# A change to a kernel

A Trainium2 kernel in raw Bass. Each change is traced through the code before it is run; then its result is given, and at the end why.

## The inputs

The reference program's inputs, by name, type and shape:

~~~text
L0_attn_X: float32 [32, 256, 128]
L0_attn_Wq: float32 [128, 1024]
L0_attn_bq: float32 [1024]
L0_attn_Wk: float32 [128, 1024]
L0_attn_Wv: float32 [128, 1024]
L0_attn_Wproj: float32 [1024, 128]
L0_attn_bproj: float32 [128]
L0_attn_Wr: float32 [128, 160]
L0_attn_br: float32 [160]
L0_attn_b_nd: float32 [10, 128]
L0_ffn_router_w: float32 [8, 128]
L0_ffn_w1: float32 [8, 512, 128]
L0_ffn_b1: float32 [8, 512]
L0_ffn_w2: float32 [8, 128, 512]
L0_ffn_b2: float32 [8, 128]
~~~

## The kernel

This version passes the check below. Parts that the changes do not touch are left out, as marked.

~~~python
from contextlib import ExitStack
import concourse.bass as bass
from concourse import mybir
ALU = mybir.AluOpType
ACT = mybir.ActivationFunctionType
AX_X = mybir.AxisListType.X
F32 = mybir.dt.float32
F32R = mybir.dt.float32r
U32 = mybir.dt.uint32
I32 = mybir.dt.int32
P = 128
BANK = 512
# ... lines 13 to 22 left out
def build(nc, X, Wq, bq, Wk, Wv, Wproj, bproj, Wr, br, b_nd, router_w, w1, b1, w2, b2, out):
    B, T, E = X.shape
    NB, WIN = b_nd.shape
    H = Wr.shape[1] // NB
    DQ = Wq.shape[1] // H
    NX, FF, _ = w1.shape
    TILES = B * T // P
    PAIRS = H // 2
    QUADS = H // 4
    FC = FF // P
    BLOCKS = B * T // BANK
    PER = BANK // P
    TOP = 2
    ROWS = BANK // 2
    RT = ROWS // P
    STEPS = B * T // ROWS
    PLACES = (TOP * B * T - NX) // ROWS + NX
    SURE = TOP * B * T // ROWS
    HALF = B // 2 + 2
    GROUPS = H // PER
# ... lines 43 to 52 left out
    with ctx:
        top = [((nc.sbuf_base + 31) // 32) * 32]
# ... lines 55 to 69 left out
        basis = sb("basis", [RS, BANK], F32R)
# ... lines 71 to 75 left out
        place = sb("place", [P, TILES, TOP], U32)
        wtop = sb("wtop", [P, TILES, TOP])
        owner = sb("owner", [1, PLACES + 1], U32)
# ... lines 79 to 83 left out
        extra = sb("extra", [P, H, 2 * P])
        top[0] = extra_at
        w2_raw = sb("w2_raw", [P, NX, FF])
        val_at = top[0]
        val = sb("val", [P, 2, H * DQ])
        rT0 = sb("rT0", [RS, GROUPS // 2, 2, T], F32R)
        probT_at = top[0]
        probT = sb("probT", [P, 4, 3 * P])
        low_at = top[0]
        low = sb("low", [P, LB, 2])
        total = sb("total", [P, PB, 2])
        inv = sb("inv", [P, PB, 2])
        qk_at = top[0]
        qk = sb("qk", [P, 2, 2, T])
        prob_at = top[0]
        prob = sb("prob", [P, PB, 2 * P])
        xq = sb("xq", [P, T])
        xq_hi = sb("xq_hi", [P, 2, T], F32R)
        xq_lo = sb("xq_lo", [P, 2, T], F32R)
        upto = sb("upto", [P, P])
        keep = sb("keep", [P, 3 * P])
        between = top[0]
        gst = sb("gst", [P, 4, BANK])
        logit_at = top[0]
        logit = sb("logit", [P, LB, 2 * P])
        r_raw = sb("r_raw", [RP, BANK])
        r_hi = sb("r_hi", [RP, BANK], F32R)
        r_lo = sb("r_lo", [RP, BANK], F32R)
        rT1 = sb("rT1", [RS, GROUPS // 2, 2, T], F32R)
        headT_at = top[0]
        headT = sb("headT", [P, 2, T])
        xrow_at = top[0]
        xrow = sb("xrow", [P, XR, PER, E])
        between_end = top[0]
        rT = (rT0, rT1)
        yget_at = top[0]
        yget = sb("yget", [P, 2, PER, TOP, E])
        top[0] += 64
        weights_at = top[0]
        w2b = sb("w2b", [P, WEIGHTS, ROW2])
        placed = sb("placed", [P, ROWS_AHEAD, RT, E])
        w1b = sb("w1b", [P, 2, 2 * FF], F32R)
# ... lines 126 to 132 stand in the diff
        hid = sb("hid", [P, 2, FC, ROWS])
        top[0] = xrow_at
        yrow = sb("yrow", [P, 2, RT, E])
        assert top[0] <= between_end, (top[0], between_end)
        top[0] = yget_at
        w1raw = sb("w1raw", [P, WEIGHTS, RAW1])
        xb_hi0 = sb("xb_hi0", [P, ROWS], F32R)
        xb_lo0 = sb("xb_lo0", [P, ROWS], F32R)
        xb_hi, xb_lo = (xb_hi0, xb_hi1), (xb_lo0, xb_lo1)
        assert top[0] <= weights_at
        top[0] = yget_at
        w_raw = sb("w_raw", [P, 2, FF])
        lgT_at = top[0]
        w_turned = sb("w_turned", [P, 2, FF])
        assert top[0] <= weights_at
        top[0] = lgT_at
        lgT = sb("lgT", [P, BANK])
        top[0] = weights_at + 4 * 2 * ROW2
        w2t = sb("w2t", [P, NX, FF])
        assert top[0] <= nc.sbuf_usable_end
        top[0] = weights_at
        lg = sb("lg", [P, TILES, NX])
        ones = sb("ones", [P, P])
        lower = sb("lower", [P, P])
        zero = sb("zero", [P, P])
        bproj_bc = sb("bproj_bc", [P, E])
        b1T = sb("b1T", [P, NX * FC])
        rank = sb("rank", [P, NX])
        numi = sb("numi", [P, PLACES], I32)
        assert top[0] <= weights_at + 4 * 2 * ROW2
        lg2 = sb("lg2", [P, TILES, NX])
        one2 = sb("one2", [P, TILES, NX])
        one1 = sb("one1", [P, TILES, NX])
        scan = [sb(f"scan{n}", [P, TILES, NX]) for n in range(2)]
        chosen = sb("chosen", [P, TILES, NX])
        m1 = sb("m1", [P, TILES])
        m2 = sb("m2", [P, TILES])
        r1 = sb("r1", [P, TILES])
        ex = sb("ex", [P, TILES])
        den = sb("den", [P, TILES])
        tally = sb("tally", [P, NX])
        counts = sb("counts", [P, 2, NX])
# ... lines 175 to 179 left out
        owner_f = sb("owner_f", [1, PLACES])
        num = sb("num", [P, PLACES])
        steps = sb("steps", [P, STEPS])
        assert top[0] <= nc.sbuf_usable_end
        top[0] = xrow_at
        past = sb("past", [1, PLACES, NX])
        top[0] = prob_at
        wqk_r = sb("wqk_r", [P, 2, H * DQ])
        top[0] = qk_at
        wv_r = sb("wv_r", [P, H * DQ])
        top[0] = val_at
# ... lines 191 to 197 left out
        top[0] = probT_at
        xn = sb("xn", [P, 3, PER, P])
        assert top[0] <= low_at
        top[0] = logit_at
# ... lines 202 to 204 left out
        top[0] = headT_at
# ... lines 206 to 218 left out
        ps = ctx.enter_context(nc.psum_tensor("ps", [P, 8, BANK], F32))
        ROW = 2 * P
        skew = nc.dram_tensor("skew", [2 * H * P * ROW], F32)
        x_place = nc.dram_tensor("x_place", [PLACES * ROWS + ROWS, E], F32)
        y_place = nc.dram_tensor("y_place", [PLACES * ROWS, E], F32)
# ... lines 224 to 295 left out
        added = sem("added")
# ... lines 297 to 305 left out
        g_made = [sem(f"g_made{u}") for u in range(2 * GROUPS)]
# ... lines 307 to 318 left out
        skew_out = [sem(f"skew_out{n}") for n in range(2)]
        skew_in = [sem(f"skew_in{u}") for u in range(2 * GROUPS)]
        logit_made = sem("logit_made")
        prob_made = sem("prob_made")
        inv_made = sem("inv_made")
        norm_made = sem("norm_made")
        pT_psum = sem("pT_psum")
        pT_made = sem("pT_made")
        head_psum = sem("head_psum")
        head_made = sem("head_made")
        out_psum = sem("out_psum")
        attn_added = sem("attn_added")
        out_done = sem("out_done")
        XT_BANK, LGT_BANK, LG_BANK, W2_BANK, BASIS_BANK = (4, 6), 2, 3, (0, 1), 5
        H_BANK, Y_BANK, XB_BANK = (0, 1, 2, 3), (4, 5), (7, 6)
        S_BANK, PT_BANK, KEY_BANK, HEAD_BANK, MISC_BANK = ((0, 1), (2, 3)), 4, 5, 6, 7
        Q_MEAN_BANK, K_MEAN_BANK, V_MEAN_BANK, WR_MEAN_BANK = (0, 1), (2, 3), (0, 1), 7
        UNITS = [(0, 0, "v", 0, 0, 0), (0, 1, "g", 2, 1, 0), (0, 2, "r", 0, 0, 1), (0, 3, "g", 3, 0, 0),
                 (1, 0, "v", 0, 1, 0), (1, 1, "g", 3, 1, 0),
                 (2, 0, "v", 1, 0, 0), (2, 1, "g", 0, 0, 1), (2, 3, "g", 0, 1, 1),
                 (3, 0, "v", 1, 1, 0), (3, 1, "g", 1, 0, 1), (3, 2, "g", 1, 1, 1), (3, 3, "g", 2, 0, 1)]
        START = [(kind, k, t, 0) for _, _, kind, k, t, ahead in UNITS if ahead]
        POSITIONS_OWN = [(g, t) for _, _, kind, g, t, ahead in UNITS if kind == "g" and not ahead]
        POSITIONS_DVE = [(g, t) for _, place, kind, g, t, _ in UNITS if kind == "g" and place == 1]
        POSITIONS_AHEAD = [(g, t) for _, _, kind, g, t, ahead in UNITS if kind == "g" and ahead]
        LAG = 2
        COUNT_AT = 2
        TURN_AT = {4 * i + d: 2 * i + (d == 2) for i in range(NX // 2) for d in (1, 2)}
        ALL, UNIT_AT, TURN_UNIT = list(START), {}, []
        for i in range(B):
            for d, place_at, kind, k, t, ahead in UNITS:
                if ahead and i + 1 == B:
                    continue
                UNIT_AT.setdefault((4 * i + d, place_at), []).append(len(ALL))
                ALL.append((kind, k, t, i + ahead))
                if (d, place_at) == (1, 1) and i == COUNT_AT:
                    UNIT_AT[4 * i + d, 2] = [len(ALL)]
                    ALL.append(("c", 0, 0, i))
                if (d, place_at) in ((1, 1), (2, 1)) and 4 * i + d in TURN_AT:
                    UNIT_AT[4 * i + d, 4 - d] = [len(ALL)]
                    TURN_UNIT.append(len(ALL))
                    ALL.append(("w", TURN_AT[4 * i + d], 0, i))
        DS = 4 * B
        MOVES = (1, 3, 3, 3)
# ... lines 363 to 374 stand in the diff
            kind, k, t, seq = ALL[n]
            if kind == "v":
                engine.wait_ge(val_made, 4 * seq + (2 * k + t + 1))
            elif kind == "r":
                engine.wait_ge(r_copied, seq + 1)
            elif kind == "g":
                engine.wait_ge(g_made[2 * k + t], seq + 1)
            elif kind == "w":
                engine.wait_ge(w_made, k + 1)
            else:
                engine.wait_ge(counts_taken, 1)
        block = ctx.enter_context(nc.Block())
        @block.sync
        def _(sp):
            x_v = X.rearrange("b (u p) e -> p (b u) e", p=P)
            def load_x(q):
                sp.dma_start(acc[:, 16 * q:16 * q + 16, :], x_v[:, 16 * q:16 * q + 16, :]).then_inc(x_in[q], 16)
            sp.dma_start(rw_r[:, :], router_w).then_inc(small_in, 16)
            sp.dma_start(b_r[:, :], b_nd).then_inc(small_in, 16)
            sp.dma_start(b1_r[:, :], b1.rearrange("e (c f) -> (e c) f", c=FC)).then_inc(small_in, 16)
            load_x(0)
            sp.dma_start(br_row[:, :], br.partition_broadcast(1)).then_inc(wr_in, 16)
            sp.dma_start(wr_r[:, :], Wr).then_inc(wr_in, 16)
            load_x(1)
            sp.dma_start(bq_row[:, :], bq.partition_broadcast(1)).then_inc(wq_in, 16)
            sp.dma_start(wqk_r[:, 0, :], Wq).then_inc(wq_in, 16)
            load_x(2)
            load_x(3)
            sp.dma_start(wqk_r[:, 1, :], Wk).then_inc(wk_in, 16)
            sp.dma_start(wv_r[:, :], Wv).then_inc(wv_in, 16)
            sp.wait_ge(fill_made, 1)
            sp.dma_start(skew_rows(0, 0, H, P, P, ROW),
                         fill[:, :].unsqueeze(1).broadcast_to([P, H, P])).then_inc(filled, 16)
            def write_unit(i, g, t):
                sp.wait_ge(g_made[2 * g + t], i + 1)
                wait_from(sp, skew_in[2 * g + t], i * 16)
                src = gst[:, 2 * (g % 2) + t, :].rearrange("p (h j) -> p h j", h=PER)
                sp.dma_start(skew_rows(t, PER * g, PER, 0, P, ROW), src).then_inc(skew_out[t], 16)
                if t == 1:
                    sp.dma_start(skew_rows(t, PER * g, PER, P, P, ROW), src).then_inc(skew_out[t], 16)
            def read_unit(i, g, t):
                sp.wait_ge(skew_out[t], (i * GROUPS + g + 1) * 16 * (t + 1))
# ... lines 417 to 423 left out
                        read_unit(i, *units[n - 1])
                read_unit(i, *units[-1])
            def spread_weights(seq):
                par = seq % 2
                sp.wait_ge(r_low, seq + 1)
                for u in range(2 * GROUPS):
                    wait_from(sp, g_made[u], seq - 1)
                for s, part in enumerate((r_hi, r_hi, r_lo)):
                    for a in range(2):
                        sp.dma_start(rT[par][s * PER * NB:(s + 1) * PER * NB, :, a, :].bitcast(F32),
                                     part[a * PER * NB:(a + 1) * PER * NB, :].bitcast(F32).rearrange("p (k q) -> p k q", q=T)
                                     ).then_inc(r_in[par], 16)
            out_v = out.rearrange("b (u p) e -> p (b u) e", p=P)
            def store(n):
                sp.wait_ge(added, 2 * TOP * (n + 1))
                sp.wait_ge(attn_added, QUADS * (2 * n + 2))
                sp.dma_start(out_v[:, PER * n:PER * n + PER, :], acc[:, PER * n:PER * n + PER, :]).then_inc(out_done, 16)
            zeros = zero[:, :].unsqueeze(1).broadcast_to([P, RT, E])
            zero_v = x_place[:, :].rearrange("(n p r) e -> n p r e", p=P, r=RT)
            def zero_block(n):
                sp.dma_start(zero_v[n, :, :, :], zeros).then_inc(zeroed, 16)
            def zero_pads(experts_of):
                sp.wait_ge(owner_made, 1)
                for e in experts_of:
                    row = sp.value_load(pad_row[0:1, e:e + 1], min_val=0, max_val=PLACES * ROWS)
                    sp.dma_start(x_place[bass.ds(row, ROWS), :].rearrange("(p r) e -> p r e", r=RT), zeros).then_inc(zeroed, 16)
            def fetch_rows(n):
                wait_from(sp, spread[n % XR], n // XR * 128)
                sp.dma_start(xrow[:, n % XR, :, :], x_v[:, PER * n:PER * n + PER, :]).then_inc(xrow_in[n % XR], 16)
            def load_turn(e):
                if e >= 2:
                    sp.wait_ge(misc_psum, TURN_UNIT[e - 2] + 1)
                sp.dma_start(w_raw[:, e % 2, :].rearrange("f (c h) -> f c h", c=FC),
                             w1[e, :, :].rearrange("(c f) h -> f c h", c=FC)).then_inc(w_in[e % 2], 16)
            def store_turn(e):
                sp.wait_ge(w_made, e + 1)
                sp.dma_start(w1_d[e, :, 0:FF], w_turned[:, e % 2, :]).then_inc(w_out[e % 2], 16)
            def others(q):
                if q - 1 in TURN_AT:
                    store_turn(TURN_AT[q - 1])
                    if TURN_AT[q - 1] + 2 < NX:
                        load_turn(TURN_AT[q - 1] + 2)
# ... lines 466 to 473 stand in the diff
                    if block_at[n] + 4 == q:
                        store(n)
            def sequence(i, more=True):
                others(4 * i)
                write_unit(i, *POSITIONS_OWN[0])
                write_unit(i, *POSITIONS_OWN[1])
                if more:
                    spread_weights(i + 1)
                read_unit(i, *POSITIONS_OWN[0])
                read_unit(i, *POSITIONS_OWN[1])
                others(4 * i + 1)
                if i == HALF - 1:
                    first_rows(1)
                positions(i, POSITIONS_OWN[2:])
                others(4 * i + 2)
                if i == HALF - 1:
                    first_rows(2)
                if more:
                    positions(i + 1, POSITIONS_AHEAD[:2])
                    others(4 * i + 3)
                    if i == HALF - 1:
                        first_rows(3)
                    positions(i + 1, POSITIONS_AHEAD[2:])
                else:
                    others(4 * i + 3)
            spread_weights(0)
            sp.dma_start(w2_raw[:, :, :], w2.rearrange("e h f -> h e f")).then_inc(w2_in, 16)
            sp.dma_start(wproj[:, :, :], Wproj.rearrange("(k d) e -> d k e", d=P)).then_inc(proj_in, 16)
            sp.dma_start(bproj_bc[:, :], bproj.partition_broadcast(P)).then_inc(bproj_in, 16)
            sp.wait_ge(filled, 16)
            write_unit(0, *POSITIONS_AHEAD[0])
            sp.wait_ge(w2_psum, NX)
            read_unit(0, *POSITIONS_AHEAD[0])
            positions(0, POSITIONS_AHEAD[1:])
            sp.wait_ge(w2_made, NX)
            sp.dma_start(w2_d[:, :, 0:FF].rearrange("e p c -> p e c"), w2t[:, :, :]).then_inc(w2_put, 16)
            load_turn(0)
            load_turn(1)
            sp.wait_ge(small_made, 3)
            sp.dma_start(w1_d[:, :, FF:RAW1].rearrange("e p c -> p e c"),
                         b1T[:, :].rearrange("p (e c) -> p e c", c=FC)).then_inc(biases_put, 16)
            sp.dma_start(w2_d[:, :, FF:ROW2].rearrange("e p c -> p e c"), b2.partition_broadcast(P)).then_inc(biases_put, 16)
            sp.wait_ge(zero_made, 1)
            expert = {}
            def first_weights(b):
                g = b % WEIGHTS
                wait_from(sp, w1_low, b - WEIGHTS + 1)
                e = expert[b] = sp.value_load(owner[0:1, b:b + 1], min_val=0, max_val=NX - 1)
                sp.dma_start(w1raw[:, g, :], w1_d[bass.ds(e, 1), :, :].rearrange("a p c -> p (a c)")
                             ).then_inc(w1raw_in[g], 16)
            def second_weights(b):
                g = b % WEIGHTS
                wait_from(sp, y_made, b - WEIGHTS + 1)
                sp.dma_start(w2b[:, g, :], w2_d[bass.ds(expert[b], 1), :, :].rearrange("a p c -> p (a c)")
                             ).then_inc(w2b_in[g], 16)
            xp_v = x_place[:, :].rearrange("(u p) e -> p u e", p=P)
            yp_v = y_place[:, :].rearrange("(u p) e -> p u e", p=P)
            def block_rows(b, v):
                wait_from(sp, xb_psum, b - (ROWS_AHEAD - 1))
                sp.dma_start(placed[:, v, 0:RT, :], xp_v[:, RT * b:RT * b + RT, :]).then_inc(rows_in[v], 16)
            def block_out(b, u):
                sp.wait_ge(y_made, b + 1)
                sp.dma_start(yp_v[:, RT * b:RT * b + RT, :], yrow[:, u, :, :]).then_inc(y_out[u], 16)
            def experts(b, u, v):
                if b + WEIGHTS < PLACES:
# ... lines 539 to 547 stand in the diff
                    for u in range(2):
                        sp.wait_ge(w_out[u], NX // 2 * 16)
                    sp.wait_ge(biases_put, 32)
                    sp.wait_ge(w2_put, 16)
                    for n in range(XR):
                        sp.wait_ge(spread[n], TILES * TOP // XR * 16)
# ... lines 554 to 565 stand in the diff
            for b in range(PLACES):
                experts(b, b % 2, b % ROWS_AHEAD)
            block_out(PLACES - 1, (PLACES - 1) % 2)
            for i in range(HALF, B):
                sequence(i, i + 1 < B)
            for n in range(BLOCKS):
                if block_at[n] + 4 >= DS:
                    store(n)
            sp.wait_ge(out_done, 16 * BLOCKS)
        XN_DVE = (5, 6, 8, 9, 11, 12, 14, 15)
        def xn_ready(engine, k):
            dve_blocks = sum(1 for b in XN_DVE if b <= k)
            if k in XN_DVE:
                engine.wait_ge(xn_dve, dve_blocks)
            else:
                engine.wait_ge(xn_pool, k + 1 - dve_blocks)
        @block.gpsimd
        def _(pool):
            nc.gpsimd.memset(ident[:, :], 0.0).then_inc(const_made, 1)
            nc.gpsimd.memset(flip[:, :], 0.0).then_inc(const_made, 1)
            nc.gpsimd.memset(ones[:, :], 1.0).then_inc(const_made, 1)
            nc.gpsimd.memset(minus[:, :], -1.0).then_inc(const_made, 1)
            pool.wait_ge(const_made, 4)
            nc.gpsimd.affine_select(out=ident[:, :], in_=ident[:, :], compare_op=ALU.not_equal, fill=1.0, base=0,
                                    pattern=[[-1, P]], channel_multiplier=1).then_inc(const_made, 1)
            nc.gpsimd.affine_select(out=flip[:, :], in_=flip[:, :], compare_op=ALU.not_equal, fill=1.0, base=1 - P,
                                    pattern=[[1, P]], channel_multiplier=1).then_inc(const_made, 1)
            nc.gpsimd.memset(rwT[:, :], 0.0).then_inc(rwT_zero, 1)
            nc.gpsimd.memset(fill[:, :], -NEG).then_inc(fill_made, 1)
            for t in (pick_hi, pick_lo):
                nc.gpsimd.memset(t[:, :, :], 0.0).then_inc(pick_zero, 1)
            nc.gpsimd.memset(group[:, :, :, :], 0.0).then_inc(pick_zero, 1)
            pool.wait_ge(pick_zero, 3)
            nc.gpsimd.affine_select(out=pick_hi[:, :, :], in_=pick_hi[:, :, :], compare_op=ALU.not_equal, fill=1.0, base=0,
                                    pattern=[[0, RS // NB], [-1, NB]], channel_multiplier=1).then_inc(pick_zero, 1)
            nc.gpsimd.affine_select(out=pick_lo[:, :, :], in_=pick_lo[:, :, :], compare_op=ALU.not_equal, fill=1.0, base=0,
                                    pattern=[[0, RS // NB], [-1, NB]], channel_multiplier=1).then_inc(pick_zero, 1)
            nc.gpsimd.affine_select(out=group[:, :, :, :], in_=group[:, :, :, :], compare_op=ALU.not_equal, fill=1.0, base=0,
                                    pattern=[[0, 3], [-1, PER], [0, NB]], channel_multiplier=1).then_inc(pick_made, 1)
            pool.wait_ge(pick_zero, 5)
            nc.gpsimd.memset(pick_hi[:, PER:2 * PER, :], 0.0).then_inc(pick_made, 1)
            nc.gpsimd.memset(pick_lo[:, 0:PER, :], 0.0).then_inc(pick_made, 1)
# ... lines 608 to 621 left out
            nc.gpsimd.iota(numi[:, :], [[1, PLACES]], base=0, channel_multiplier=0).then_inc(scan_const, 1)
# ... lines 623 to 673 left out
            def spread_row(m):
                n, tile, k = m // (PER * TOP), m // TOP, m % TOP
                if m == 0:
                    pool.wait_ge(route, 2)
                    pool.wait_ge(zeroed, (PLACES - SURE + NX) * 16)
# ... lines 679 to 682 left out
            def fetch_row(m):
                n, t, k = m // (PER * TOP), m // TOP % PER, m % TOP
                if m == 0:
                    pool.wait_ge(y_out[0], (PLACES + 1) // 2 * 16)
                    pool.wait_ge(y_out[1], PLACES // 2 * 16)
                if m % (PER * TOP) == 0:
                    wait_from(pool, added, 2 * TOP * (n - 1))
# ... lines 690 to 699 left out
            def moves(q):
                for m in moves_at(spread_at, q):
                    spread_row(m)
                for m in moves_at(fetch_at, q):
                    fetch_row(m)
            def sequence(i, par, start, heads=True, more=True):
                for d in range(QUADS if heads else LAG):
# ... lines 707 to 709 left out
                    if here(i, d - 1, heads, start):
                        pool.wait_ge(inv_made, i * QUADS + d)
                        norms(i, d - 1, 0)
                        norms(i, d - 1, 1)
                    if heads:
                        if 4 * i + d < BLOCKS:
# ... lines 716 to 728 left out
            for i in range(B):
                if i == HALF:
                    for b in range(PLACES):
# ... lines 732 to 735 left out
        def _(act):
# ... lines 737 to 746 left out
            def turned(k):
                act.wait_ge(xnT_psum, k + 1)
                nc.scalar.copy(xnT[:, k * BANK:(k + 1) * BANK], ps[:, XT_BANK[k % 2], :]).then_inc(xnT_made, 1)
# ... lines 750 to 759 left out
            def values(count, seq, half, tile):
                act.wait_ge(misc_psum, count + 1)
                wait_from(act, head_psum, (seq - 1) * QUADS + (half + 1) * QUADS // 2)
                nc.scalar.copy(val[:, tile, half * BANK:(half + 1) * BANK], ps[:, MISC_BANK, :]).then_inc(val_made, 1)
# ... lines 764 to 767 left out
            def positions(count, seq, g, t):
                act.wait_ge(misc_psum, count + 1)
                wait_from(act, skew_out[t], (seq * GROUPS + g - 1) * 16 * (t + 1))
# ... lines 771 to 790 left out
            def exponentials(i, pair, t):
                cols = slice(t * P, (t + 1) * P)
                act.wait_ge(logit0_made if t == 0 else logit_made, i * PAIRS + pair + 1)
                if t == 0:
                    wait_from(act, pT_psum, i * PAIRS + pair + 1 - PB // 2)
                for h in (2 * pair, 2 * pair + 1):
                    ins = nc.scalar.activation(prob[:, h % PB, cols], logit[:, h % LB, cols], ACT.Exp,
                                               scale=-1.0, bias=low[:, h % LB, t:t + 1],
                                               accum_out=total[:, h % PB, t:t + 1])
                if t == 1:
                    ins.then_inc(prob_made, 1)
            def heads_out(i, quad):
                act.wait_ge(head_psum, i * QUADS + (quad + 1))
                wait_from(act, out_psum, i * QUADS + quad)
                nc.scalar.copy(headT[:, :, :].rearrange("p n t -> p (n t)"),
                               ps[:, HEAD_BANK, :]).then_inc(head_made, 1)
            def sequence(i, start, heads=True, more=True):
                def units(d, place):
                    for n in UNIT_AT.get((4 * i + d, place), []):
                        unit(n)
                for d in range(QUADS if heads else LAG):
                    to_come = heads and (d + 1 < QUADS or more)
                    later = (i, 2 * (d + 1)) if d + 1 < QUADS else (i + 1, 0)
                    units(d, 0)
                    if to_come:
                        keys(*later)
                    if heads:
                        exponentials(i, 2 * d, 0)
                    if here(i, d - 2, heads, start):
                        heads_out(i, d - 2)
                    units(d, 1)
                    if heads:
                        exponentials(i, 2 * d, 1)
                    units(d, 2)
                    if to_come:
                        keys(later[0], later[1] + 1)
                    units(d, 3)
                    if heads:
                        exponentials(i, 2 * d + 1, 0)
                        exponentials(i, 2 * d + 1, 1)
                    if 4 * i + d == 7:
                        act.wait_ge(route, 1)
# ... lines 833 to 838 stand in the diff
                        wait_from(act, y_psum, b - 1)
                        act.wait_ge(w1_low, b + 1)
                    act.wait_ge(hid_psum, b * FC + c + 1)
                    nc.scalar.activation(hid[:, u, c, :], ps[:, H_BANK[c], 0:ROWS], ACT.Gelu,
                                         bias=b1b[:, u, c:c + 1]).then_inc(hid_made, 1)
            def high_part(b, u):
                act.wait_ge(xb_psum, b + 1)
                wait_from(act, hid_psum, (b - 1) * FC)
                nc.scalar.copy(xb_hi[u][:, :], ps[:, XB_BANK[u], 0:ROWS]).then_inc(xb_high, 1)
            deviations(0, 0, 16)
            turned(0)
            turned(1)
            unit(0)
            turned(2)
            deviations(1, 16, TILES)
            high_weights(0, 1.0)
            turned(3)
            high_weights(1, -SCALE)
            for k in range(4, BLOCKS):
                turned(k)
                if k % 4 == 1:
                    turned_logits(k // 4 - 1)
                if 0 < k - 4 < len(START):
                    unit(k - 4)
                if 7 <= k < 11:
                    turned_w2(2 * (k - 7))
                    turned_w2(2 * (k - 7) + 1)
                if k == 14:
                    act.wait_ge(wv_split, 2)
                    keys(0, 0)
            turned_logits(3)
# ... lines 870 to 877 stand in the diff
                sequence(i, 0, more=i + 1 < B)
            sequence(B, 0, heads=False, more=False)
        @block.vector
        def _(dve):
            chain = [0]
            def link(ins):
                chain[0] += 1
                ins.then_inc(route_chain, 1)
                dve.wait_ge(route_chain, chain[0])
            def take_stats(q):
                dve.wait_ge(x_in[q], 16)
                for n in range(16 * q, 16 * q + 16):
                    ins = nc.vector.bn_stats(stats[:, n, :], acc[:, n, :])
                ins.then_inc(stats_made, 1)
            def variances(lo, hi):
                s = slice(lo, hi)
                mean_e, dev_e, mean_o, dev_o = (stats[:, s, n] for n in (1, 2, 4, 5))
                link(nc.vector.tensor_tensor(mean[:, s], mean_e, mean_o, ALU.add))
                link(nc.vector.tensor_scalar(mean[:, s], mean[:, s], 0.5, None, ALU.mult))
                link(nc.vector.tensor_tensor(std[:, s], mean_e, mean_o, ALU.subtract))
                link(nc.vector.scalar_tensor_tensor(out=std[:, s], in0=std[:, s], scalar=0.25, in1=std[:, s],
                                                    op0=ALU.mult, op1=ALU.mult))
                link(nc.vector.tensor_tensor(var[:, s], dev_e, dev_o, ALU.add))
                link(nc.vector.scalar_tensor_tensor(out=var[:, s], in0=var[:, s], scalar=1.0 / E, in1=std[:, s],
                                                    op0=ALU.mult, op1=ALU.add))
                nc.vector.tensor_scalar(var[:, s], var[:, s], EPS, None, ALU.add).then_inc(var_ready, 1)
            def inverse_deviations(n, lo, hi):
                dve.wait_ge(std_ready, n + 1)
                nc.vector.reciprocal(rstd[:, lo:hi], std[:, lo:hi]).then_inc(rstd_ready, 1)
            def centre(dst, bank, cols, made):
                nc.vector.scalar_tensor_tensor(out=dst, in0=ps[:, bank, 0:cols], scalar=-1.0 / E, in1=dst,
                                               op0=ALU.mult, op1=ALU.add).then_inc(made, 1)
            take_stats(0)
            dve.wait_ge(stats_made, 1)
            variances(0, 16)
            dve.wait_ge(mean_psum, 1)
            centre(wr_r[:, :], WR_MEAN_BANK, H * NB, wr_centred)
            dve.wait_ge(wr_centred, 1)
            nc.vector.tensor_copy(wr_hi[:, :], wr_r[:, :]).then_inc(wr_split, 1)
            dve.wait_ge(small_made, 4)
            nc.vector.tensor_copy(brev_hi[:, :], brev[:, :]).then_inc(brev_split, 1)
            dve.wait_ge(wr_split, 1)
# ... lines 920 to 953 left out
            for k in range(2):
                centre(wqk_r[:, 0, k * BANK:(k + 1) * BANK], Q_MEAN_BANK[k], BANK, qk_centred)
            inverse_deviations(1, 16, TILES)
            dve.wait_ge(mean_psum, 5)
            for k in range(2):
                centre(wqk_r[:, 1, k * BANK:(k + 1) * BANK], K_MEAN_BANK[k], BANK, qk_centred)
# ... lines 960 to 962 left out
            for k in range(2):
                centre(wv_r[:, k * BANK:(k + 1) * BANK], V_MEAN_BANK[k], BANK, wv_centred)
# ... lines 965 to 990 left out
            def routing(q):
# ... lines 992 to 1033 left out
                elif q == 11:
                    per_block = [1, PLACES, NX]
# ... lines 1036 to 1038 left out
                    link(nc.vector.tensor_scalar(owner[:, 0:PLACES], owner_f[:, :], float(NX - 1), None, ALU.min))
# ... lines 1040 to 1074 left out
            def copy_probs(i, pair):
                h = 2 * pair % 4
                dve.wait_ge(pT_psum, i * PAIRS + pair + 1)
                wait_from(dve, head_psum, i * QUADS + pair // 2)
# ... lines 1079 to 1099 left out
            def positions(n):
                _, g, t, seq = ALL[n]
                dve.wait_ge(misc_psum, n + 1)
                wait_from(dve, skew_out[t], (seq * GROUPS + g - 1) * 16 * (t + 1))
                nc.vector.tensor_copy(gst[:, 2 * (g % 2) + t, :], ps[:, MISC_BANK, :]).then_inc(g_made[2 * g + t], 1)
            def inverses(i, quad):
                h = 4 * quad % PB
                dve.wait_ge(prob_made, i * PAIRS + 2 * quad + 2)
                wait_from(dve, norm_made, 8 * (i * QUADS + quad - 1))
                nc.vector.reciprocal(inv[:, h:h + 4, :], total[:, h:h + 4, :]).then_inc(inv_made, 1)
            def sequence(i, start, heads=True, more=True):
                for d in range(QUADS if heads else LAG):
                    q = QUADS * i + d
                    if here(i, d - 1, heads, start):
                        inverses(i, d - 1)
                    if heads:
                        for t in range(2):
                            dve.wait_ge(skew_in[2 * d + t], (i + 1) * 16)
                        bias_sums(i, 2 * d)
                        for n in UNIT_AT.get((q, 1), []):
                            if ALL[n][0] == "g":
                                positions(n)
                    if here(i, d - 1, heads, start):
                        copy_probs(i, 2 * (d - 1))
                    if heads:
                        if q == 4 * COUNT_AT + 1:
                            take_counts(UNIT_AT[q, 2][0])
                        bias_sums(i, 2 * d + 1)
                    if here(i, d - 1, heads, start):
                        copy_probs(i, 2 * (d - 1) + 1)
                    if here(i, d - 2, heads, start):
                        add_heads(i, d - 2)
                    if heads:
                        routing(q)
                        for j, at_q in enumerate(rows_at):
                            if at_q - 1 == q:
                                norm_rows(j)
                        for n in range(BLOCKS):
                            for later in range(TOP):
                                if add_at(n, later) == q:
                                    add_rows(n, 2 * later)
                                    add_rows(n, 2 * later + 1)
            def add_heads(i, quad):
                dve.wait_ge(out_psum, i * QUADS + (quad + 1))
# ... lines 1144 to 1149 stand in the diff
            def add_rows(n, d):
# ... lines 1151 to 1157 stand in the diff
                    x = acc[:, PER * n + t, :]
                    ins = nc.vector.scalar_tensor_tensor(out=x, in0=yget[:, par, t, k, :],
                                                         scalar=wtop[:, PER * n + t, k:k + 1], in1=x,
                                                         op0=ALU.mult, op1=ALU.add)
                ins.then_inc(added, 1)
            def low_x(b, u):
                dve.wait_ge(xb_high, b + 1)
                wait_from(dve, hid_psum, (b - 1) * FC)
                nc.vector.tensor_tensor(xb_lo[u][:, :], ps[:, XB_BANK[u], 0:ROWS], xb_hi[u][:, :].bitcast(F32),
                                        ALU.subtract).then_inc(xb_low, 1)
            def block_y(b, u, k):
                dve.wait_ge(y_psum, b + 1)
                wait_from(dve, y_out[u], k * 16)
                nc.vector.tensor_tensor(yrow[:, u, :, :], ps[:, Y_BANK[u], 0:ROWS].rearrange("p (t e) -> p t e", t=RT),
                                        w2b[:, b % WEIGHTS, FF:ROW2].unsqueeze(1).broadcast_to([P, RT, E]),
                                        ALU.add).then_inc(y_made, 1)
            def experts(b, u, k):
                if b + 1 < PLACES:
                    low_x(b + 1, 1 - u)
                if b > 0:
                    block_y(b - 1, 1 - u, k if u == 1 else k - 1)
            for i in range(B):
                if i == HALF:
                    for t in range(2):
                        dve.wait_ge(skew_out[t], (HALF * GROUPS + 3 - t) * 16 * (t + 1))
                    low_x(0, 0)
                    for b in range(PLACES):
                        experts(b, b % 2, b // 2)
                    block_y(PLACES - 1, (PLACES - 1) % 2, (PLACES - 1) // 2)
                sequence(i, 0, more=i + 1 < B)
            sequence(B, 0, heads=False, more=False)
            for n in range(BLOCKS):
                for later in range(TOP):
                    if add_at(n, later) >= DS:
                        add_rows(n, 2 * later)
                        add_rows(n, 2 * later + 1)
        @block.tensor
        def _(pe):
            pe.wait_ge(const_made, 6)
            pe.wait_ge(small_in, 48)
            for n, (src, rows, cols) in enumerate(((rw_r, NX, E), (b_r, NB, WIN), (b1_r, NX * FC, P))):
                nc.tensor.transpose(ps[0:cols, n, 0:rows], src[:, :], ident[0:rows, 0:rows]).then_inc(small_psum, 1)
            pe.wait_ge(small_made, 2)
            nc.tensor.matmul(ps[0:NB, 3, 0:WIN], bT[:, :], flip[:, :], start=True, stop=True).then_inc(small_psum, 1)
            def column_sums(bank, weights, bias):
                cols = BANK if bank != WR_MEAN_BANK else H * NB
# ... lines 1204 to 1213 left out
            def router(j):
# ... lines 1215 to 1218 left out
                for c in range(PER):
                    k = PER * j + c
                    mm = nc.tensor.matmul(ps[32 * c:32 * c + 32, LGT_BANK, :], rwT[:, :], xnT[:, k * BANK:(k + 1) * BANK],
# ... lines 1222 to 1239 left out
            def turn_x(b, v, turn):
                if b == 1:
                    pe.wait_ge(attn_added, HALF * QUADS - 2)
# ... lines 1243 to 1265 left out
            def experts(b, u, k, v, turn):
                if b + 1 < PLACES:
# ... lines 1268 to 1271 left out
            def unit(count):
# ... lines 1273 to 1275 left out
                if kind == "v":
                    rows, cols = slice(tile * P, (tile + 1) * P), slice(n * BANK, (n + 1) * BANK)
# ... lines 1278 to 1298 left out
            def units(i, d, place):
                for n in UNIT_AT.get((QUADS * i + d, place), []):
# ... lines 1301 to 1318 left out
            def logits(i, quad):
                for pair in (2 * quad, 2 * quad + 1):
# ... lines 1321 to 1328 left out
            def values(i, quad):
                if quad == 0:
                    pe.wait_ge(val_made, 4 * i + 2)
                if quad == -2:
                    pe.wait_ge(val_made, 4 * i)
                pe.wait_ge(pT_made, i * PAIRS + 2 * quad + 2)
                wait_from(pe, attn_added, i * QUADS + quad)
                for pair in range(2):
                    for s in range(2):
                        q = slice(pair * T, (pair + 1) * T) if s == 0 else slice(pair * T + P, (pair + 1) * T)
                        p = slice(0, T) if s == 0 else slice(T, 3 * P)
                        for n in range(2):
                            hh = 4 * quad + 2 * pair + n
# ... lines 1342 to 1346 left out
            def outputs(i, quad):
                pe.wait_ge(head_made, i * QUADS + (quad + 1))
                for t in range(2):
                    for pair in range(2):
                        mm = nc.tensor.matmul(ps[:, HEAD_BANK, t * E:(t + 1) * E],
                                              headT[:, pair, t * P:(t + 1) * P],
                                              wproj[:, (2 * quad + pair) % PAIRS, :],
                                              start=(pair == 0), stop=(pair == 1))
                mm.then_inc(out_psum, 1)
            def sequence(i, start, heads=True, more=True):
                for d in range(QUADS if heads else LAG):
                    to_come = heads and (d + 1 < QUADS or more)
                    later = (i, 2 * (d + 1)) if d + 1 < QUADS else (i + 1, 0)
                    if to_come:
                        keys(*later)
# ... lines 1362 to 1370 left out
                    if to_come:
                        keys(later[0], later[1] + 1)
# ... lines 1373 to 1393 left out
            for k in range(2):
                column_sums(Q_MEAN_BANK[k], wqk_r[:, 0, k * BANK:(k + 1) * BANK], bq_row[:, k * BANK:(k + 1) * BANK])
# ... lines 1396 to 1399 left out
            for k in range(2):
                column_sums(K_MEAN_BANK[k], wqk_r[:, 1, k * BANK:(k + 1) * BANK], None)
# ... lines 1402 to 1405 left out
            for k in range(2):
                column_sums(V_MEAN_BANK[k], wv_r[:, k * BANK:(k + 1) * BANK], None)
            pe.wait_ge(basis_made, 2)
            for k in range(4, BLOCKS):
# ... lines 1410 to 1432 left out
            for i in range(B):
                if i == HALF:
                    unit_taken(pe, UNIT_AT[QUADS * HALF, 0][0] - 1)
                    turn_x(0, 0, 0)
                    pe.wait_ge(logit_made, HALF * PAIRS)
                    pe.wait_ge(pT_made, HALF * PAIRS - 2)
                    pe.wait_ge(key_made, HALF * PAIRS + 2)
                    for b in range(PLACES):
                        experts(b, b % 2, b // 2, b % ROWS_AHEAD, b // ROWS_AHEAD)
                    expert_out(PLACES - 1, (PLACES - 1) % 2, (PLACES - 1) // 2)
                    pe.wait_ge(y_made, PLACES)
# ... lines 1444 to 1466 left out
~~~

## The check

Each version is built for the chip and then run in the instruction-level simulator with its race detector on. The run must end, and the outputs must be finite and agree with the reference within bounds. A version can fail by a data race, a semaphore race, a deadlock, NaN or inf, wrong values, a read of memory that it has not written, or a refusal by the build. The simulator fills memory that was never written with NaN and refuses most reads of bytes that still belong to an earlier tile. The race detector takes semaphore waits and drains, with what follows from them, as order. Queue order serves between TensorE's matmuls and transposes, except in the row-tile case below; on another engine it does not order a compute instruction's write after an earlier compute instruction's read, whatever the distance. It also counts as data races, when nothing orders them, two engines on one PSUM bank and 32-partition quadrant, reads included; two matmuls from different row tiles of one tiling mode into one bank and quadrant; and two Pool instructions in which different Q7 cores both read or both write the same 16 partitions, the cores being counted from each operand's start partition. A wait on an engine's compute instruction covers its earlier compute instructions. Most reads of SBUF or PSUM bytes last written under another tensor's name are refused, padding included.

## Change 1, to the kernel above

~~~diff
--- before.py
+++ after.py
@@ -126,7 +126,7 @@
         b1b = sb("b1b", [P, 2, FC])
         weights_end = top[0]
         assert top[0] <= nc.sbuf_usable_end, (top[0], nc.sbuf_usable_end)
-        top[0] = between
+        top[0] = between + 4 * BANK
         xb_hi1 = sb("xb_hi1", [P, ROWS], F32R)
         xb_lo1 = sb("xb_lo1", [P, ROWS], F32R)
         top[0] = logit_at
@@ -363,12 +363,13 @@
         def moves_from(q):
             at_q = [q + n for n in range(DS - q) for _ in range(MOVES[(q + n) % QUADS])]
             return at_q[:TILES * TOP]
-        spread_at, fetch_at = moves_from(4 * 4), moves_from(4 * HALF + 1)
+        spread_at, fetch_at = moves_from(4 * 4 + 1), moves_from(4 * HALF + 1)
         assert spread_at[-1] < 4 * HALF - 3 and fetch_at[-1] < DS - 3
         rows_at = [spread_at[4 * j] for j in range(TILES // 2)]
         block_at = [fetch_at[8 * n + 7] for n in range(BLOCKS)]
         def add_at(n, later):
-            return max(block_at[n] + 1 + later, QUADS * (2 * n + 2) + 1)
+            own = QUADS * (2 * n + 2) + 1 if n + 1 < BLOCKS else 0
+            return max(block_at[n] + 1 + later, own)
         def moves_at(table, q):
             return [m for m, at_q in enumerate(table) if at_q == q]
         def unit_taken(engine, n):
@@ -466,8 +467,8 @@
                 for n in range(SURE, PLACES):
                     if (n - SURE) // 2 == q:
                         zero_block(n)
-                if 13 <= q < 16:
-                    zero_pads(range(3 * (q - 13), min(3 * (q - 12), NX)))
+                if 13 <= q < 17:
+                    zero_pads(range(2 * (q - 13), 2 * (q - 12)))
                 for n in range(BLOCKS):
                     if rows_at[2 * n] - 2 == q:
                         fetch_rows(n)
@@ -539,9 +540,9 @@
                     first_weights(b + WEIGHTS)
                 if b + 3 < PLACES:
                     block_rows(b + 3, (v + 3) % ROWS_AHEAD)
+                if b + 1 < PLACES:
+                    second_weights(b + 1)
                 if b > 0:
-                    if b + 1 < PLACES:
-                        second_weights(b + 1)
                     block_out(b - 1, 1 - u)
             def first_rows(d):
                 if d == 1:
@@ -554,12 +555,11 @@
                     first_weights(0)
                     block_rows(0, 0)
                 elif d == 2:
+                    first_weights(1)
                     block_rows(1, 1)
-                    first_weights(1)
+                else:
                     second_weights(0)
-                else:
                     first_weights(2)
-                    second_weights(1)
                     block_rows(2, 2)
             for i in range(HALF):
                 sequence(i)
@@ -833,6 +833,8 @@
                         nc.scalar.activation(ex[:, :], m2[:, :], ACT.Exp).then_inc(route_exp, 1)
             def experts(b, u):
                 if b + 1 < PLACES:
+                    if b == 0:
+                        act.wait_ge(skew_out[1], (HALF * GROUPS + 1) * 32)
                     high_part(b + 1, 1 - u)
                 for c in range(FC):
                     if c == 0:
@@ -870,8 +872,6 @@
             keys(0, 1)
             for i in range(B):
                 if i == HALF:
-                    for t in range(2):
-                        act.wait_ge(skew_out[t], (HALF * GROUPS + 3 - t) * 16 * (t + 1))
                     high_part(0, 0)
                     for b in range(PLACES):
                         experts(b, b % 2)
@@ -1144,6 +1144,9 @@
                 wait_from(dve, attn_added, i * QUADS + quad)
                 seq = i if quad >= 0 else i - 1
                 dve.wait_ge(bproj_added, seq // 2 + 1)
+                for later in range(TOP):
+                    if QUADS * i + quad + LAG - 1 == add_at(BLOCKS - 1, later):
+                        dve.wait_ge(added, 2 * TOP * (BLOCKS - 1) + 2 * later + 2)
                 x = acc[:, 2 * seq:2 * seq + 2, :]
                 nc.vector.tensor_tensor(x, ps[:, HEAD_BANK, 0:2 * E].rearrange("p (t e) -> p t e", t=2), x,
                                         ALU.add).then_inc(attn_added, 1)
@@ -1151,7 +1154,9 @@
                 k, par = d // 2, n % 2
                 if d == 0:
                     dve.wait_ge(fetched[par], (n // 2 + 1) * (PER * TOP * 16))
-                    dve.wait_ge(attn_added, QUADS * (2 * n + 2))
+                    dve.wait_ge(attn_added, min(QUADS * (2 * n + 2), add_at(n, 0) - 1))
+                if d == 2:
+                    dve.wait_ge(attn_added, min(QUADS * (2 * n + 2), add_at(n, 1) - 1))
                 if d >= 2:
                     dve.wait_ge(added, 2 * TOP * n + (d - 1))
                 for t in (2 * (d % 2), 2 * (d % 2) + 1):
~~~

### Trace

1. Hunks in order.
   - `xb_hi1`/`xb_lo1` start at `between + 4 * BANK` instead of `between`, still over `gst`.
   - `spread_at` starts one step later (`4 * 4 + 1`). `add_at` drops the own-sequence bound for the last block.
   - `zero_pads` covers q = 13..16, two experts each.
   - SP `experts` issues `second_weights(b + 1)` for b = 0 too. `first_rows` is reordered.
   - ACT loses its two `skew_out` waits before `high_part(0, 0)` and gains one before `high_part(1, 1)`.
   - DVE `add_heads` gains waits on `added`. `add_rows` gets smaller `attn_added` waits and a new one at d = 2.

2. Constants. Four `load_x` calls of 16 give TILES = 64, so BLOCKS = 16. T = 256 fits `qk` and ROW, hence B = 32, DS = 128, HALF = 18. `BANK // 2` rows as two tiles give E = 128. QUADS = GROUPS = 4, and the pad ranges fit NX = 8. PLACES = 16376 // 256 + 8 = 71 and SURE = 64.

3. Placement. `top[0]` counts bytes, and one `gst` slot is 512 * 4 = 2048 bytes. The offset 4 * 512 = 2048 is therefore slot 1. Two tiles of 256 fp32 columns take 1024 + 1024 bytes, exactly slot 1. From `gst[:, 2 * (g % 2) + t, :]`, slot 1 holds even g with t = 1: units (0,1) and (2,1). Slot 0 is no longer shared.

4. Is slot 1 free when ACT writes `xb_hi1`? From UNITS, AHEAD = (0,0), (0,1), (1,0), (1,1), (2,0) and OWN = (2,1), (3,0), (3,1). The last slot-1 use before the experts is (0,1) of sequence 18. Each t = 1 unit adds 32 to `skew_out[1]`, and (0,1) is the 73rd unit. The wait `(HALF * GROUPS + 1) * 32` is 73 * 32. Could (1,1) supply part of that count? SP calls `positions(i + 1, POSITIONS_AHEAD[:2])` first, and its closing `read_unit` waits for (18 * 4 + 0 + 1) * 32 before (1,1) is issued. The count means what it should.

5. First writers of the new tiles. `high_part(1, 1)` runs in ACT `experts(0)`, directly after the new wait. `low_x(1, 1)` on DVE writes `xb_lo1`; DVE keeps both waits, 75 * 16 and 74 * 32, ahead of `low_x(0, 0)`. Both are covered.

6. Does the removed ACT wait protect anything else? `high_part(0, 0)` writes `xb_hi0`, over the old `w_turned`. It waits `xb_psum` >= 1. PE reaches `turn_x(0, 0, 0)` after `unit_taken` for the last sequence-17 unit. The printed `first_rows(1)` waits for `w_out` before `block_rows(0, 0)` issues the rows of that block. The line of `turn_x` that waits for `rows_in` is left out, but the change does not touch it. `hid` over `logit` is written after `hid_psum`, which follows `xb_high` increments later in ACT's stream than the exponentials. A wait on such an increment covers the earlier reads.

7. Who writes slot 1 after the experts? (2,1) of sequence 18 at d = 0, place 1, by DVE, sooner than slot 0's next use was. DVE `positions` waits `misc_psum` >= n + 1. PE issues that unit only after all 71 experts and `pe.wait_ge(y_made, PLACES)`, so the matmuls reading `xb_hi1`/`xb_lo1` are covered. DVE's own reads in `low_x` precede `xb_low` and those matmuls. The copy writes all 512 columns, so SP's later DMA reads bytes written under `gst`.

8. Spread schedule. From q = 17: three moves at each of 17, 18, 19, then ten per four steps. 9 + 110 gives 119 by q = 63, then 1, 3, 3, 2 at 64..67. The last is 67 < 69, so the assert holds. `fetch_at` is unchanged and ends at 123 < 125.

9. Does `fetch_rows` now wait on a later Pool step? Taking two slots as the tighter case (XR is left out), n = 4 is fetched at spread_at[32] - 2 = 27 and needs moves to index 23, at q = 26. n = 6 is fetched at 33 and needs index 39, at 32. n = 9 is fetched at 43 and needs 63, at 42. In the old table n = 5 had the same distance of one (30 against 29). Is SP at `others(27)` needed by Pool at 26? Pool there waits `inv_made` i*4+2, from DVE `inverses` at d = 2, whose bias rows were read in earlier steps. SP has also finished (0,0) and (0,1) by then. No cycle.

10. `zero_pads`: q = 13..16 gives experts 0-1, 2-3, 4-5, 6-7. `zeroed` reaches (7 + 8) * 16 = 240, the value `spread_row(0)` waits for at q = 17. SP issues the last pair in `others(16)`, before that step's other work. The earliest call is still at 13. This agrees.

11. Weights. `first_rows` sets `expert[0]` at d = 1, `expert[1]` at d = 2 and `expert[2]` in the last arm. `second_weights(0)` follows `expert[0]`; `second_weights(1)` in `experts(0)` follows `expert[1]`. Ahead of it SP waits `w1_low` >= 1 in `first_weights(3)` (taking WEIGHTS = 3). That part is made from `w1raw` of block 0, which does not use `w2b`. `block_rows(3, ...)` asks at most for early `xb_psum`. For b >= 1 the order is as before: `y_made` b - 1, then `block_out` b. The first load over the old `zero` bytes comes later than it did, after the same waits.

12. Last block's adds. block_at[15] = 123, so add_at(15, 0) = 124 and add_at(15, 1) = 125, both below DS. They touch tiles 60..63, of sequences 30 and 31, whose attention adds are not finished.
   - q = 124: `add_heads(31, -2)` makes `attn_added` 123. `add_rows(15, 0)` waits min(128, 123) = 123. Met, and it orders tiles 60, 61.
   - q = 125: `add_heads(31, -1)` matches 124 - 1 + 1 = 124 and waits `added` >= 62. Fifteen blocks gave 60, and d = 0, 1 gave two more. Then `attn_added` is 124; `add_rows(15, 2)` waits 124 and `added` 61, and d = 3 waits 62.
   - q = 126: `add_heads(31, 0)` matches 125 and waits 64. Both halves of the second add are counted.

13. Could these hang? At 124 DVE waits `fetched[1]` >= 1024, fed by Pool up to q = 123. Pool's block 15 waits `added` >= 56, i.e. blocks to 13, whose adds are at 118 and 119. Pool at 123 needs DVE's `inverses` of 123 only. No cycle. `bproj_added` 16 was already waited for by `add_heads` of sequence 30, and it covers block 15.

14. For n < 15, add_at - 1 >= 8n + 8, so the min is the old number. The d = 2 wait repeats a satisfied one. `store(15)` at q = 127 waits `added` 64 and `attn_added` 128, so both late kinds of add land before the output DMA. Changing the order of sums alters only rounding.

15. Weighing. No fault was found. The riskiest new access is DVE mixing `add_rows(15, ...)` with `add_heads` on the same `acc` tiles; the waits at 123, 62, 124 and 64 close it. Next is `xb_hi1` over slot 1, closed by the 73 * 32 wait and, afterwards, by `misc_psum`. The residual doubt is in the lines left out. The forecast is a pass.

Verdict before the run: it passes the check (chance of passing: 88 in 100).

### Result

The version passed the check. It also gave the right result on a Trainium2 chip.

## Why change 1 passed

A near version deadlocked:

~~~text
DeadlockException: Deadlock detected!
simulate(): machine quiescent with 21 timeline(s) still parked — deadlock:
  core 0 I-11910: parked on SemWait { wait: SyncWait { sync_type: semaphore, id: 192, ant_name: Some("logit0_made"), wait_mode: sem_ge_imm, wait_value: Some(251), wait_reg: None }, receive_overhead_ns: 4 }
  core 0 I-17439: parked on SemWait { wait: SyncWait { sync_type: semaphore, id: 233, ant_name: Some("attn_added"), wait_mode: sem_ge_imm, wait_value: Some(128), wait_reg: None }, receive_overhead_ns: 7 }
[cut]
~~~

From that version to this one:

~~~diff
--- before.py
+++ after.py
@@ -1145,4 +1145,7 @@
                 seq = i if quad >= 0 else i - 1
                 dve.wait_ge(bproj_added, seq // 2 + 1)
+                for later in range(TOP):
+                    if QUADS * i + quad + LAG - 1 == add_at(BLOCKS - 1, later):
+                        dve.wait_ge(added, 2 * TOP * (BLOCKS - 1) + 2 * later + 2)
                 x = acc[:, 2 * seq:2 * seq + 2, :]
                 nc.vector.tensor_tensor(x, ps[:, HEAD_BANK, 0:2 * E].rearrange("p (t e) -> p t e", t=2), x,
@@ -1152,5 +1155,7 @@
                 if d == 0:
                     dve.wait_ge(fetched[par], (n // 2 + 1) * (PER * TOP * 16))
-                    dve.wait_ge(attn_added, QUADS * (2 * n + 2))
+                    dve.wait_ge(attn_added, min(QUADS * (2 * n + 2), add_at(n, 0) - 1))
+                if d == 2:
+                    dve.wait_ge(attn_added, min(QUADS * (2 * n + 2), add_at(n, 1) - 1))
                 if d >= 2:
                     dve.wait_ge(added, 2 * TOP * n + (d - 1))
~~~

The place most easily broken is the last block's routed add. Change 1 lets `add_at(15, 0)` = 124 and `add_at(15, 1)` = 125, while the final attention adds still lie ahead on the same DVE stream.

At 124 `add_heads(31, -2)` brings `attn_added` to 123. `add_rows(15, 0)` waits `min(128, 123)`, and the second add waits `min(128, 124)`, so DVE never waits for its own later increments. In the other direction, `dve.wait_ge(added, ...)` asks 62 at 125 and 64 at 126. These order the read-modify-writes of `acc` tiles 60 to 63, which the checker's rule requires because queue order alone does not serve on DVE.

The near version kept `dve.wait_ge(attn_added, QUADS * (2 * n + 2))`, which is 128 for n = 15. Only DVE's `add_heads` increments `attn_added`, and the five still missing come after that wait. The message shows `attn_added` parked at 128, which among the printed waits can only be this one: SP's `store(15)` asks the same value, but only after `added` 64, which DVE stopped here never reaches. It also shows `logit0_made` parked at 251 = 31 * 8 + 2 + 1, the first exponentials of step 125. DVE supplied sums through step 124 and stopped. The deciding rule, a wait ahead of its own increments, comes from the code, confirmed by the message.

The trace in hindsight. The forecast was right. Step 12 decided it: 123 and 124 for `attn_added`, 62 and 64 for `added`, recounted and correct. Step 13 closed the other wait in that place: `fetched[1]` at 1024, with Pool needing `added` only at 56. The slot-1 count (73 * 32), the spread table ending at 67 and the `zeroed` total of 240 also recount. Steps 6 and 9 rest partly on left-out lines: the `rows_in` wait in `turn_x`, and XR, taken as two. The passing run settles both doubts for the simulator; the separate chip run gave the right result.

To carry over. When an add is moved ahead of other adds to the same buffer on one engine, check that its semaphore wait asks no more than that engine has already issued, and that each later add waits for the moved one.
